# A change to a kernel

A Trainium2 kernel in raw Bass. Each change is traced through the code before it is run; then its result is given, and at the end why.

## The inputs

From the reference program:

~~~python
kernel_name = 'mk_lm_tower_d1_tok_ids256_r4_a6d926'
~~~

The reference program's inputs, by name, type and shape:

~~~text
x: int32 [8, 512]
mask_BSS_b0_1: bool [8, 512, 512]
fside_BSS_rel_dist: float32 [8, 512, 512]
L0_tok_atom_embed: float32 [100, 64]
L0_tok_neighbor_embed: float32 [100, 64]
L0_tok_w_rd: float32 [64]
L0_tok_w1: float32 [128, 64]
L0_tok_b1: float32 [64]
L0_tok_gamma: float32 [64]
L0_tok_beta: float32 [64]
L0_tok_w2: float32 [64, 64]
L0_tok_b2: float32 [64]
L0_attn_Wq_comp: float32 [64, 64]
L0_attn_Wkv_comp: float32 [64, 64]
L0_attn_Wqc: float32 [64, 48]
L0_attn_Wqr: float32 [64, 16]
L0_attn_Wkc: float32 [64, 48]
L0_attn_Wkr: float32 [64, 16]
L0_attn_Wv: float32 [64, 64]
L0_ffn_Wq_pk: float32 [64, 512]
L0_ffn_pk_keys: float32 [2, 64, 8, 32]
L0_ffn_Wq: float32 [64, 512]
L0_ffn_keys_table: float32 [32768, 64]
L0_ffn_values_table: float32 [32768, 64]
L0_ffn_Wo: float32 [512, 64]
~~~

## The kernel

This version passes the check below. Parts that the changes do not touch are left out, as marked.

~~~python
import concourse.bass as bass
from concourse import mybir
from contextlib import ExitStack
F32 = mybir.dt.float32
U32 = mybir.dt.uint32
U8 = mybir.dt.uint8
ALU = mybir.AluOpType
ACT = mybir.ActivationFunctionType
AX = mybir.AxisListType
P = 128
NB, T, D = 8, 512, 64
NT = T // P
H = 8
NK = 64
TOPK = 16
LANES = 2 * H
SLOTS = 8
EPS = 1e-5
LOW = -3.0e38
STAIR = [(0, 1, 16), (1, 1, 8), (2, 2, 5), (4, 4, 3), (8, 8, 1)]
NC = sum(na * nb for _, na, nb in STAIR)
class Phase:
    def __init__(self, plan, full, free, banks):
        self.uses, self.at = {}, {}
        self.full_sem, self.free_sem, self.banks = full, free, banks
        for step, bank in plan:
            self.at[step] = (bank, self.uses.get(bank, 0))
            self.uses[bank] = self.uses.get(bank, 0) + 1
    def bank(self, step):
        return self.banks[self.at[step][0]]
    def full(self, step):
        return self.full_sem[self.at[step][0]]
    def free(self, step):
        return self.free_sem[self.at[step][0]]
    def wait_full(self, eng, b, step):
        bank, n = self.at[step]
        eng.wait_ge(self.full_sem[bank], b * self.uses[bank] + n + 1)
    def wait_free(self, eng, b, step):
        bank, n = self.at[step]
        eng.wait_ge(self.free_sem[bank], b * self.uses[bank] + n + 1)
    def wait_room(self, eng, b, step):
        bank, n = self.at[step]
        if n:
            eng.wait_ge(self.free_sem[bank], b * self.uses[bank] + n)
    def wait_all_free(self, eng, b):
        for bank, k in self.uses.items():
            eng.wait_ge(self.free_sem[bank], b * k + k)
def attention_plan(heads, projected):
    plan = []
    for h in range(heads):
        if projected:
            plan += [(f"k{h}", "M0"), (f"q{h}", "M1")]
        plan += [(f"S{h},{i}", f"S{i % 2}") for i in range(NT)]
        plan += [(f"P{h},{i}", f"T{i % 2}") for i in range(NT)]
        plan += [(f"o{h}", "O0")]
    return plan
FRONT = ([(f"rel{j}", f"T{j % 2}") for j in range(NT)]
# ... lines 58 to 62 left out
BACK = attention_plan(H, True) + [("out", "M0")]
def tower(nc, d, out):
    ctx = ExitStack()
    with ctx:
        def sb(name, shape, dt=F32):
            return ctx.enter_context(nc.sbuf_tensor(name, shape, dt))
        def sem(name):
            return ctx.enter_context(nc.semaphore(name))
        CONST = ["ident", "noteye", "causal", "iota", "head_base", "w1", "b1", "gamma", "beta", "b2"]
        K64 = ["cosq", "sinq", "cosk", "sink", "w2", "wcomp", "wq", "wpk", "wo"]
        HIGH = ["wrd", "wk_a", "wk_b", "wv"]
# ... lines 74 to 90 left out
        tok = sb("tok", [P, NT, D])
# ... lines 92 to 96 left out
        sim = sb("sim", [P, NT, LANES * NK])
        prob = [sb(f"prob{i}", [P, T]) for i in range(2)]
        ropeA, ropeB = prob[0][0:D, :], prob[1][0:D, :]
        negmax = sb("negmax", [P, 2])
        psum = sb("psum", [P, 2])
        pinv = sb("pinv", [P, 2])
        oT = sb("oT", [D, H, T])
        best = sb("best", [P, LANES, TOPK])
        besti = sb("besti", [P, LANES, TOPK], U32)
        bestf = sb("bestf", [P, LANES, TOPK])
        cand = sb("cand", [P, H, NC])
        candi = sb("candi", [P, H, NC])
        fin = sb("fin", [P, H, TOPK])
        finp = sb("finp", [P, H, TOPK], U32)
# ... lines 111 to 114 left out
        wgt = sb("wgt", [P, NT, H * TOPK])
        rows = sb("rows", [P, SLOTS, TOPK, 2 * D])
        kv = sb("kv", [P, NT, H, 2 * D])
        lnT_cur = sb("lnT_cur", [D, T])
        tok_cur = sb("tok_cur", [P, NT, D])
        khT = [sb(f"khT{i}", [D, T]) for i in range(2)]
        qhT = [sb(f"qhT{i}", [D, T]) for i in range(2)]
        y = sb("y", [P, NT, D])
        names = ["T0", "T1", "M0", "M1", "S0", "S1", "O0", "O1"]
        banks = {n: ctx.enter_context(nc.psum_tensor(n, [P, 512], F32)) for n in names}
        front = Phase(FRONT, {n: sem("front_full_" + n) for n in names},
                      {n: sem("front_free_" + n) for n in names}, banks)
        back = Phase(BACK, {n: sem("back_full_" + n) for n in names},
                     {n: sem("back_free_" + n) for n in names}, banks)
        weights_in, rel_in, adj_in, ids_in = sem("weights_in"), sem("rel_in"), sem("adj_in"), sem("ids_in")
# ... lines 130 to 136 left out
        front_max, front_norm = sem("front_max"), sem("front_norm")
        back_max, back_norm = sem("back_max"), sem("back_norm")
        fin_ready, fin_exp = sem("fin_ready"), sem("fin_exp")
        idx_ready = sem("idx_ready")
        slot_free = sem("slot_free")
        rows_in = [sem(f"rows_in{i}") for i in range(SLOTS)]
        cur_ready = sem("cur_ready")
        y_out = sem("y_out")
        pe_holds, pool_holds, dve_holds = sem("pe_holds"), sem("pool_holds"), sem("dve_holds")
        vec = sem("vec")
        NW = 16 * len(w)
        TILES = NT * H
        block = ctx.enter_context(nc.Block())
        def hold(eng, own):
            eng.sem_inc(own, 1)
        @block.sync
        def _(sp):
            for n in w:
                dst = w[n][:, :] if n not in HIGH else w[n][D:P, :]
                sp.dma_start(dst, d[n]).then_inc(weights_in, 16)
            def load(b):
                if not isinstance(b, int):
                    front.wait_full(sp, b - 1, "rel3")
                    sp.wait_ge(emb_in, (b - 1) * 64 + 64)
                one = bass.ds(b, 1)
                sp.dma_start(ids[:, :], d["x"][one, :, :].rearrange("b p t -> p (b t)")).then_inc(ids_in, 16)
                sp.dma_start(adj[:, :, :], d["adj"][one, :, :].rearrange("b (t p) j -> p (b t) j", p=P)).then_inc(adj_in, 16)
                sp.dma_start(rel[:, :, :], d["rel"][one, :, :].rearrange("b (t p) j -> p (b t) j", p=P)).then_inc(rel_in, 16)
            def store(b):
                back.wait_free(sp, b, "out")
                one = bass.ds(b, 1)
                sp.dma_start(out[one, :, :].rearrange("b (t p) n -> p (b t) n", p=P), y[:, :, :]).then_inc(y_out, 16)
            sp.sem_inc(y_out, 16)
            load(0)
            with sp.Fori(0, NB - 1) as c:
                load(c + 1)
                store(c)
            store(NB - 1)
            sp.wait_ge(y_out, 16 * NB + 16)
        @block.gpsimd
        def _(pool):
            def gather_embeddings(b):
                pool.wait_ge(ids_in, b * 16 + 16)
                if not isinstance(b, int):
                    front.wait_full(pool, b - 1, "nbr")
                    front.wait_full(pool, b - 1, "emb")
                hold(pool, pool_holds)
                for t in range(NT):
                    pool.indirect_dma_start(emb[:, t, :], None, d["embed"], bass.IndirectOffsetOnAxis(ids[:, t:t + 1], 0)).then_inc(emb_in, 16)
            def gather_rows(c):
                for t in range(NT):
                    pool.wait_ge(idx_ready, c * NT + t + 1)
                    for h in range(H):
                        g = t * H + h
                        pool.wait_ge(slot_free, c * TILES + g + 1)
                        hold(pool, pool_holds)
                        for s in range(TOPK):
                            pool.indirect_dma_start(rows[:, g % SLOTS, s, :], None, d["table"],
                                                    bass.IndirectOffsetOnAxis(idx[:, t, h * TOPK + s:h * TOPK + s + 1], 0)).then_inc(rows_in[g % SLOTS], 16)
            gather_embeddings(0)
            with pool.Fori(0, NB - 1) as c:
                gather_embeddings(c + 1)
                gather_rows(c)
            gather_rows(NB - 1)
        @block.tensor
        def _(pe):
            mm = nc.tensor.matmul
            def transposes(ph, b, step, parts, width):
                ph.wait_room(pe, b, step)
                if width < P:
                    hold(pe, pe_holds)
                for t, a in enumerate(parts):
                    last = nc.tensor.transpose(ph.bank(step)[0:width, t * P:(t + 1) * P], a, w["ident"][:, :])
                last.then_inc(ph.full(step), 1)
            def attend(ph, b, heads, before, queries, keys, values, norm):
                order = [(h, i) for h in range(heads) for i in range(NT)]
                def scores(h, i):
                    if i == 0:
                        before(h)
                    step = f"S{h},{i}"
                    ph.wait_room(pe, b, step)
                    n = (i + 1) * P
                    mm(ph.bank(step)[:, 0:n], queries(h)[:, i * P:(i + 1) * P], keys(h)[:, 0:n],
                       start=True, stop=True).then_inc(ph.full(step), 1)
                scores(0, 0)
                for n, (h, i) in enumerate(order):
                    if n + 1 < len(order):
                        scores(*order[n + 1])
                    pe.wait_ge(norm, b * len(order) + n + 1)
                    transposes(ph, b, f"P{h},{i}", [prob[i % 2][:, k * P:(k + 1) * P] for k in range(i + 1)], P)
                    if i == NT - 1:
                        ph.wait_free(pe, b, f"P{h},{i - 1}")
                        ph.wait_free(pe, b, f"P{h},{i}")
                        ph.wait_room(pe, b, f"o{h}")
                        for k in range(NT):
                            last = mm(ph.bank(f"o{h}")[0:D, k * P:], values(h, k), probT[:, k, k * P:],
                                      start=(k == 0), stop=(k == NT - 1))
                        last.then_inc(ph.full(f"o{h}"), 1)
            def run_front(b):
# ... lines 236 to 252 left out
                front.wait_free(pe, b, "silu")
                front.wait_room(pe, b, "tok")
                for t in range(NT):
                    last = mm(front.bank("tok")[:, t * D:(t + 1) * D], actT[:, t * P:(t + 1) * P], w["w2"][:, :], start=True, stop=True)
                last.then_inc(front.full("tok"), 1)
                pe.wait_ge(ln_ready, b * 2 + 1)
                transposes(front, b, "ln1", [hid[:, t, :] for t in range(NT)], D)
                front.wait_free(pe, b, "ln1")
                front.wait_room(pe, b, "comp")
                mm(front.bank("comp")[:, :], w["wcomp"][:, :], lnT[:, :], start=True, stop=True).then_inc(front.full("comp"), 1)
                front.wait_free(pe, b, "comp")
                for step, lhs, lo in (("qA", "wq_a", 0), ("qB", "wq_b", 0), ("kA", "wk_a", D), ("kB", "wk_b", D)):
                    front.wait_room(pe, b, step)
                    hold(pe, pe_holds)
                    mm(front.bank(step)[0:D, :], w[lhs][lo:lo + D, :], compT[lo:lo + D, :], start=True, stop=True).then_inc(front.full(step), 1)
                front.wait_room(pe, b, "v")
                hold(pe, pe_holds)
# ... lines 270 to 283 left out
                for m in range(4):
                    front.wait_room(pe, b, f"qpk{m}")
                    mm(front.bank(f"qpk{m}")[:, :], w["wpk"][:, m * P:(m + 1) * P], lnT[:, :], start=True, stop=True).then_inc(front.full(f"qpk{m}"), 1)
                front.wait_free(pe, b, "qpk2")
                front.wait_free(pe, b, "qpk3")
                for t in range(NT):
                    for s in range(2):
                        front.wait_room(pe, b, f"sim{t},{s}")
                        for g in range(2):
                            m = 2 * s + g
                            last = mm(front.bank(f"sim{t},{s}")[:, g * 256:(g + 1) * 256], qpkT[:, m, t * P:(t + 1) * P],
                                      w["keys"][:, m * 256:(m + 1) * 256], start=True, stop=True)
                        last.then_inc(front.full(f"sim{t},{s}"), 1)
                front.wait_all_free(pe, b)
            def run_back(c):
                pe.wait_ge(cur_ready, c + 1)
                pe.wait_ge(slot_free, c * TILES + TILES + SLOTS)
                def before(h):
                    transposes(back, c, f"k{h}", [kv[:, t, h, :] for t in range(NT)], P)
                    back.wait_room(pe, c, f"q{h}")
                    hold(pe, pe_holds)
                    mm(back.bank(f"q{h}")[0:D, :], w["wq"][:, h * D:(h + 1) * D], lnT_cur[:, :], start=True, stop=True).then_inc(back.full(f"q{h}"), 1)
                    back.wait_free(pe, c, f"k{h}")
                    back.wait_free(pe, c, f"q{h}")
                attend(back, c, H, before, lambda h: qhT[h % 2], lambda h: khT[h % 2], lambda h, k: kv[:, k, h, D:2 * D], back_norm)
                back.wait_free(pe, c, f"o{H - 1}")
                back.wait_room(pe, c, "out")
                for t in range(NT):
                    for h in range(H):
                        last = mm(back.bank("out")[:, t * D:(t + 1) * D], oT[:, h, t * P:(t + 1) * P], w["wo"][:, h * D:(h + 1) * D],
                                  start=(h == 0), stop=(h == H - 1))
                last.then_inc(back.full("out"), 1)
                back.wait_all_free(pe, c)
            pe.wait_ge(weights_in, NW)
            run_front(0)
            with pe.Fori(0, NB - 1) as c:
                run_front(c + 1)
                run_back(c)
            run_back(NB - 1)
        @block.scalar
        def _(act):
            fn = nc.scalar.activation
            def copy(ph, b, step, dst, src, scale=1.0):
                ph.wait_full(act, b, step)
                fn(dst, src, ACT.Copy, scale=scale).then_inc(ph.free(step), 1)
            def rstd(b, n):
                act.wait_ge(var_ready, b * 3 + n + 1)
                fn(stat[:, 2, :], stat[:, 1, :], ACT.Ln).then_inc(log_done, 1)
                act.wait_ge(log_done, b * 3 + n + 1)
                fn(stat[:, 3, :], stat[:, 2, :], ACT.Exp, scale=-0.5).then_inc(rstd_ready, 1)
            def attend(ph, b, heads, before, norm_max):
                order = [(h, i) for h in range(heads) for i in range(NT)]
                def exps(n):
                    h, i = order[n]
                    if i == 0:
                        before(h)
                    if n >= 2:
                        ph.wait_full(act, b, "P%d,%d" % order[n - 2])
                    act.wait_ge(norm_max, b * len(order) + n + 1)
                    m = (i + 1) * P
                    fn(prob[i % 2][:, 0:m], ph.bank(f"S{h},{i}")[:, 0:m], ACT.Exp, bias=negmax[:, i % 2:i % 2 + 1],
                       accum_out=psum[:, i % 2:i % 2 + 1]).then_inc(ph.free(f"S{h},{i}"), 1)
                exps(0)
                for n, (h, i) in enumerate(order):
                    if n + 1 < len(order):
                        exps(n + 1)
                    step = f"P{h},{i}"
                    if i == 0 and h:
                        ph.wait_full(act, b, f"o{h - 1}")
                    copy(ph, b, step, probT[:, 0:i + 1, i * P:(i + 1) * P],
                         ph.bank(step)[:, 0:(i + 1) * P].rearrange("p (k q) -> p k q", q=P))
                    if i == NT - 1:
                        copy(ph, b, f"o{h}", oT[:, h, :], ph.bank(f"o{h}")[0:D, :])
            def run_front(b):
                for j in range(NT):
                    copy(front, b, f"rel{j}", relT[:, j, :], front.bank(f"rel{j}")[:, :])
                copy(front, b, "emb", xT[0:D, :], front.bank("emb")[0:D, :])
                copy(front, b, "nbr", xT[D:P, :], front.bank("nbr")[D:P, :], scale=w["wrd"][D:P, 0:1])
                rstd(b, 0)
                act.wait_ge(gate_in, b + 1)
                fn(gate[:, :, :], hid[:, :, :], ACT.Exp, scale=-1.0).then_inc(gate_exp, 1)
                copy(front, b, "silu", actT[:, :], front.bank("silu")[0:D, :])
                rstd(b, 1)
                copy(front, b, "ln1", lnT[:, :], front.bank("ln1")[0:D, :])
                copy(front, b, "comp", compT[:, :], front.bank("comp")[:, :])
                copy(front, b, "v", val[:, :, :], front.bank("v")[:, 0:NT * D].rearrange("p (t n) -> p t n", n=D))
                attend(front, b, 1, lambda h: None, front_max)
                rstd(b, 2)
                copy(front, b, "ln2", lnT[:, :], front.bank("ln2")[0:D, :])
                for m in range(4):
                    copy(front, b, f"qpk{m}", qpkT[:, m, :], front.bank(f"qpk{m}")[:, :])
                for t in range(NT):
                    if not isinstance(b, int):
                        act.wait_ge(fin_ready, b * NT)
                    for s in range(2):
                        copy(front, b, f"sim{t},{s}", sim[:, t, s * 512:(s + 1) * 512], front.bank(f"sim{t},{s}")[:, :])
            def fin_exps(b, t):
                act.wait_ge(fin_ready, b * NT + t + 1)
                fn(fin[:, :, :], fin[:, :, :], ACT.Exp).then_inc(fin_exp, 1)
            def keep(c):
                front.wait_free(act, c, "ln2")
                fn(lnT_cur[:, :], lnT[:, :], ACT.Copy).then_inc(cur_ready, 1)
            def run_back(c):
                def before(h):
                    copy(back, c, f"k{h}", khT[h % 2][:, :], back.bank(f"k{h}")[0:D, :])
                    copy(back, c, f"q{h}", qhT[h % 2][:, :], back.bank(f"q{h}")[0:D, :], scale=D ** -0.5)
                attend(back, c, H, before, back_max)
            act.wait_ge(weights_in, NW)
            run_front(0)
            for t in range(NT):
                fin_exps(0, t)
            with act.Fori(0, NB - 1) as c:
                keep(c)
                act.wait_ge(cur_ready, c + 1)
                run_front(c + 1)
                for t in range(NT):
                    fin_exps(c + 1, t)
                run_back(c)
            keep(NB - 1)
            run_back(NB - 1)
        @block.vector
        def _(dve):
            V = nc.vector
            steps = [0]
            def mark(ins):
                steps[0] += 1
                ins.then_inc(vec, 1)
                return steps[0]
            def wait(n):
                dve.wait_ge(vec, n)
            def done(ins):
                wait(mark(ins))
            def section_end():
                wait(steps[0])
                hold(dve, dve_holds)
                dve.sem_clear(vec)
                steps[0] = 0
            def over(a, n):
                return a.unsqueeze(len(a.shape)).to_broadcast(list(a.shape) + [n])
            def tiles(a):
                return a.unsqueeze(1).to_broadcast([P, NT, D])
            def grid(step):
                return front.bank(step)[:, 0:NT * D].rearrange("p (t n) -> p t n", n=D)
            def normalise(b, n, src, dst):
                done(V.tensor_reduce(stat[:, 0, :], src, AX.X, ALU.add))
                done(V.tensor_scalar(stat[:, 0, :], stat[:, 0, :], 1.0 / D, None, ALU.mult))
                done(V.tensor_tensor(dst, src, over(stat[:, 0, :], D), ALU.subtract))
                done(V.tensor_tensor(sq[:, :, :], dst, dst, ALU.mult))
                done(V.tensor_reduce(stat[:, 1, :], sq[:, :, :], AX.X, ALU.add))
                V.tensor_scalar(stat[:, 1, :], stat[:, 1, :], 1.0 / D, EPS, ALU.mult, ALU.add).then_inc(var_ready, 1)
                dve.wait_ge(rstd_ready, b * 3 + n + 1)
            def attend(ph, b, heads, norm_max, norm):
                order = [(h, i) for h in range(heads) for i in range(NT)]
                def maxima(n):
                    h, i = order[n]
                    step = f"S{h},{i}"
                    S = ph.bank(step)
                    ph.wait_full(dve, b, step)
                    done(V.tensor_tensor(S[:, i * P:(i + 1) * P], S[:, i * P:(i + 1) * P], w["causal"][:, :], ALU.add))
                    if n >= 2:
                        ph.wait_free(dve, b, "S%d,%d" % order[n - 2])
                    V.tensor_reduce(negmax[:, i % 2:i % 2 + 1], S[:, 0:(i + 1) * P], AX.X, ALU.max, negate=True).then_inc(norm_max, 1)
                maxima(0)
                for n, (h, i) in enumerate(order):
                    if n + 1 < len(order):
                        maxima(n + 1)
                    ph.wait_free(dve, b, f"S{h},{i}")
                    j = i % 2
                    done(V.reciprocal(pinv[:, j:j + 1], psum[:, j:j + 1]))
                    m = (i + 1) * P
                    V.tensor_scalar(prob[j][:, 0:m], prob[j][:, 0:m], pinv[:, j:j + 1], None, ALU.mult).then_inc(norm, 1)
            def run_front(b):
                dve.wait_ge(rel_in, b * 16 + 16)
                dve.wait_ge(adj_in, b * 16 + 16)
                for t in range(NT):
                    own = rel[:, t, t * P:(t + 1) * P]
                    n = mark(V.tensor_tensor(own, own, w["noteye"][:, :], ALU.mult))
                wait(n)
                for t in range(NT):
                    last = V.tensor_tensor(rel[:, t, :], rel[:, t, :], adj[:, t, :], ALU.mult)
                last.then_inc(rel_masked, 1)
                front.wait_full(dve, b, "h")
                if not isinstance(b, int):
                    front.wait_full(dve, b - 1, "ln2")
                V.tensor_tensor(gate[:, :, :], grid("h"), tiles(w["b1"][:, :]), ALU.add).then_inc(front.free("h"), 1)
                front.wait_free(dve, b, "h")
                normalise(b, 0, gate[:, :, :], hid[:, :, :])
                done(V.tensor_tensor(hid[:, :, :], hid[:, :, :], over(stat[:, 3, :], D), ALU.mult))
                done(V.tensor_tensor(hid[:, :, :], hid[:, :, :], tiles(w["gamma"][:, :]), ALU.mult))
                V.tensor_tensor(hid[:, :, :], hid[:, :, :], tiles(w["beta"][:, :]), ALU.add).then_inc(gate_in, 1)
                dve.wait_ge(gate_exp, b + 1)
                done(V.tensor_scalar(gate[:, :, :], gate[:, :, :], 1.0, None, ALU.add))
                done(V.reciprocal(gate[:, :, :], gate[:, :, :]))
                V.tensor_tensor(hid[:, :, :], hid[:, :, :], gate[:, :, :], ALU.mult).then_inc(silu_ready, 1)
                front.wait_full(dve, b, "tok")
                V.tensor_tensor(tok[:, :, :], grid("tok"), tiles(w["b2"][:, :]), ALU.add).then_inc(front.free("tok"), 1)
                front.wait_free(dve, b, "tok")
                front.wait_full(dve, b, "silu")
                normalise(b, 1, tok[:, :, :], hid[:, :, :])
                V.tensor_tensor(hid[:, :, :], hid[:, :, :], over(stat[:, 3, :], D), ALU.mult).then_inc(ln_ready, 1)
                for dst, a, s, cos, sin in ((qT, "qA", "qB", "cosq", "sinq"), (kT, "kA", "kB", "cosk", "sink")):
                    front.wait_full(dve, b, a)
                    V.tensor_tensor(ropeA[:, :], front.bank(a)[0:D, :], w[cos][:, :], ALU.mult).then_inc(front.free(a), 1)
                    front.wait_full(dve, b, s)
                    V.tensor_tensor(ropeB[:, :], front.bank(s)[0:D, :], w[sin][:, :], ALU.mult).then_inc(front.free(s), 1)
                    front.wait_free(dve, b, a)
                    front.wait_free(dve, b, s)
                    if dst is qT:
                        done(V.tensor_tensor(dst[:, :], ropeA[:, :], ropeB[:, :], ALU.add))
                    else:
                        V.tensor_tensor(dst[:, :], ropeA[:, :], ropeB[:, :], ALU.add).then_inc(qk_ready, 1)
                attend(front, b, 1, front_max, front_norm)
                front.wait_full(dve, b, "att")
                V.tensor_tensor(tok[:, :, :], grid("att"), tok[:, :, :], ALU.add).then_inc(front.free("att"), 1)
                front.wait_free(dve, b, "att")
                front.wait_full(dve, b, "ln1")
                normalise(b, 2, tok[:, :, :], hid[:, :, :])
                V.tensor_tensor(hid[:, :, :], hid[:, :, :], over(stat[:, 3, :], D), ALU.mult).then_inc(ln_ready, 1)
                section_end()
            def top(b, t):
                front.wait_free(dve, b, f"sim{t},0")
                front.wait_free(dve, b, f"sim{t},1")
                done(V.tensor_copy(fsum[:, 0, :], sim[:, t, 0:H]))
                def top16(lanes, src, vals, inds):
                    m = [mark(V.max(vals(r)[:, 0:8], src(r))) for r in range(lanes)]
                    for r in range(lanes):
                        wait(m[r])
                        n = mark(V.max_index(inds(r)[:, 0:8], vals(r)[:, 0:8], src(r)))
                        m[r] = n
                    for r in range(lanes):
                        wait(m[r])
                        m[r] = mark(V.match_replace(src(r), vals(r)[:, 0:8], src(r), LOW))
                    for r in range(lanes):
                        wait(m[r])
                        m[r] = mark(V.max(vals(r)[:, 8:16], src(r)))
                    for r in range(lanes):
                        wait(m[r])
                        m[r] = mark(V.max_index(inds(r)[:, 8:16], vals(r)[:, 8:16], src(r)))
                    wait(m[-1])
                top16(LANES, lambda r: sim[:, t, r * NK:(r + 1) * NK], lambda r: best[:, r, :], lambda r: besti[:, r, :])
                mark(V.tensor_copy(bestf[:, 0:H, :], besti[:, 0:H, :]))
                done(V.tensor_scalar(bestf[:, H:LANES, :], besti[:, H:LANES, :], float(NK), None, ALU.mult))
                at = 0
                for a, na, nb in STAIR:
                    for src, dst in ((best, cand), (bestf, candi)):
                        n = mark(V.tensor_tensor(
                            dst[:, :, at:at + na * nb].rearrange("p h (a b) -> p h a b", b=nb),
                            src[:, 0:H, a:a + na].unsqueeze(3).to_broadcast([P, H, na, nb]),
                            src[:, H:LANES, 0:nb].unsqueeze(2).to_broadcast([P, H, na, nb]), ALU.add))
                    at += na * nb
                wait(n)
                top16(H, lambda h: cand[:, h, :], lambda h: fin[:, h, :], lambda h: finp[:, h, :])
                mark(V.tensor_copy(finf[:, :, :], finp[:, :, :]))
                done(V.tensor_copy(fsum[:, 0, :], fin[:, :, 0]))
                V.tensor_tensor(fin[:, :, :], fin[:, :, :], over(fsum[:, 0, :], TOPK), ALU.subtract).then_inc(fin_ready, 1)
                for h in range(0, H, 2):
                    lane = hot[:, :, :].rearrange("p (h s) n -> p h s n", h=2)
                    done(V.tensor_tensor(hot[:, :, :], over(finf[:, h:h + 2, :].rearrange("p h s -> p (h s)"), NC),
                                         w["iota"][:, :].unsqueeze(1).to_broadcast([P, 2 * TOPK, NC]), ALU.is_equal))
                    done(V.tensor_tensor(lane, lane, candi[:, h:h + 2, :].unsqueeze(2).to_broadcast([P, 2, TOPK, NC]), ALU.mult))
                    done(V.tensor_reduce(bestf[:, h:h + 2, :].rearrange("p h s -> p (h s)"), hot[:, :, :], AX.X, ALU.add))
                V.tensor_tensor(idx[:, t, :], bestf[:, 0:H, :].rearrange("p h s -> p (h s)"), w["head_base"][:, :], ALU.add).then_inc(idx_ready, 1)
                dve.wait_ge(fin_exp, b * NT + t + 1)
                done(V.tensor_reduce(fsum[:, 0, :], fin[:, :, :], AX.X, ALU.add))
                done(V.reciprocal(fsum[:, 1, :], fsum[:, 0, :]))
                done(V.tensor_tensor(wgt[:, t, :].rearrange("p (h s) -> p h s", h=H), fin[:, :, :], over(fsum[:, 1, :], TOPK), ALU.mult))
                section_end()
            def combine(c, t):
                marks = {}
                def scale(h):
                    g = t * H + h
                    slot = rows[:, g % SLOTS, :, :]
                    dve.wait_ge(rows_in[g % SLOTS], (c * (TILES // SLOTS) + g // SLOTS + 1) * 16 * TOPK)
                    marks[h] = mark(V.tensor_tensor(slot, slot, over(wgt[:, t, h * TOPK:(h + 1) * TOPK], 2 * D), ALU.mult))
                scale(0)
                for h in range(H):
                    if h + 1 < H:
                        scale(h + 1)
                    wait(marks[h])
                    V.tensor_reduce(kv[:, t, h, :], rows[:, (t * H + h) % SLOTS, :, :].rearrange("p s n -> p n s"), AX.X, ALU.add).then_inc(slot_free, 1)
                section_end()
            def keep(c):
                mark(V.tensor_copy(tok_cur[:, :, :], tok[:, :, :]))
                section_end()
            def run_back(c):
                attend(back, c, H, back_max, back_norm)
                back.wait_full(dve, c, "out")
                dve.wait_ge(y_out, c * 16 + 16)
                V.tensor_tensor(y[:, :, :], back.bank("out")[:, 0:NT * D].rearrange("p (t n) -> p t n", n=D), tok_cur[:, :, :], ALU.add).then_inc(back.free("out"), 1)
                back.wait_free(dve, c, "out")
                section_end()
            V.memset(y[:, :, :], 0.0).then_inc(slot_free, SLOTS)
            dve.wait_ge(weights_in, NW)
            run_front(0)
            for t in range(NT):
                top(0, t)
            with dve.Fori(0, NB - 1) as c:
                keep(c)
                run_front(c + 1)
                for t in range(NT):
                    combine(c, t)
                    top(c + 1, t)
                run_back(c)
            keep(NB - 1)
            for t in range(NT):
                combine(NB - 1, t)
            run_back(NB - 1)
def kernel(**inputs):
    import numpy as np
    import concourse.bacc as bacc
    from concourse.bass_utils import run_bass_kernel_spmd as run
    f = np.float32
    a = {k: np.asarray(v) for k, v in inputs.items()}
    def rep(v):
        return np.ascontiguousarray(np.broadcast_to(v.reshape(1, -1), (P, v.size)))
    n_rope = D // 4
    rot = np.arange(n_rope) ^ 1
    half = n_rope // 2
    theta = (f(1.0) / (f(10000.0) ** (np.arange(half, dtype=f) / f(half)))).astype(f)
    angle = np.arange(T, dtype=f)[:, None] * theta[None, :]
    cos, sin = np.ones((D, T), f), np.zeros((D, T), f)
    cos[D - n_rope:] = np.repeat(np.cos(angle).T, 2, axis=0)
    sin[D - n_rope:] = np.repeat(np.sin(angle).T, 2, axis=0)
    sin[D - n_rope::2] *= f(-1.0)
    scale = f(D ** -0.5)
    pk = a["L0_ffn_pk_keys"]
    keys = np.zeros((4, P, 4, NK), f)
    for s in range(2):
        for h in range(H):
            keys[2 * s + h // 4, (h % 4) * 32:(h % 4 + 1) * 32, h % 4, :] = pk[s, :, h, :].T
    d = {
        "x": a["x"].view(np.uint32).reshape(NB, NT, P).transpose(0, 2, 1), "adj": a["mask_BSS_b0_1"], "rel": a["fside_BSS_rel_dist"],
        "embed": np.concatenate([a["L0_tok_atom_embed"], a["L0_tok_neighbor_embed"]], axis=1),
        "table": np.concatenate([a["L0_ffn_keys_table"], a["L0_ffn_values_table"]], axis=1),
        "ident": np.eye(P, dtype=f), "noteye": (1 - np.eye(P)).astype(f),
        "causal": np.triu(np.full((P, P), LOW, f), 1),
        "iota": rep(np.arange(NC, dtype=f)), "head_base": rep(np.repeat(np.arange(H, dtype=f) * NK * NK, TOPK)),
        "cosq": cos * scale, "sinq": sin * scale, "cosk": cos, "sink": sin,
        "wrd": a["L0_tok_w_rd"].reshape(D, 1), "w1": a["L0_tok_w1"], "b1": rep(a["L0_tok_b1"]),
        "gamma": rep(a["L0_tok_gamma"]), "beta": rep(a["L0_tok_beta"]), "w2": a["L0_tok_w2"], "b2": rep(a["L0_tok_b2"]),
        "wcomp": np.concatenate([a["L0_attn_Wq_comp"], a["L0_attn_Wkv_comp"]], axis=1),
        "wq_a": np.concatenate([a["L0_attn_Wqc"], a["L0_attn_Wqr"]], axis=1),
        "wq_b": np.concatenate([a["L0_attn_Wqc"], a["L0_attn_Wqr"][:, rot]], axis=1),
        "wk_a": np.concatenate([a["L0_attn_Wkc"], a["L0_attn_Wkr"]], axis=1),
        "wk_b": np.concatenate([a["L0_attn_Wkc"], a["L0_attn_Wkr"][:, rot]], axis=1),
        "wv": a["L0_attn_Wv"], "wpk": a["L0_ffn_Wq_pk"], "wq": a["L0_ffn_Wq"],
        "keys": keys.transpose(1, 0, 2, 3).reshape(P, 4 * 4 * NK),
        "wo": a["L0_ffn_Wo"].reshape(H, D, D).transpose(1, 0, 2).reshape(D, H * D),
    }
    d = {k: np.ascontiguousarray(v) for k, v in d.items()}
    nc = bacc.Bacc("TRN2", target_bir_lowering=False, num_devices=1)
    aps = {k: nc.dram_tensor("in_" + k, v.shape, mybir.dt.from_np(v.dtype), kind="ExternalInput").ap() for k, v in d.items()}
    out = nc.dram_tensor("out", (NB, T, D), F32, kind="ExternalOutput").ap()
    tower(nc, aps, out)
    r = run(nc, [{"in_" + k: v for k, v in d.items()}], core_ids=[0])
    return r.results[0]["out"]
~~~

## The check

Each version is built for the chip and then run in the instruction-level simulator with its race detector on. The run must end, and the outputs must be finite and agree with the reference within bounds. A version can fail by a data race, a semaphore race, a deadlock, NaN or inf, wrong values, a read of memory that it has not written, or a refusal by the build. The simulator fills memory that was never written with NaN and refuses most reads of bytes that still belong to an earlier tile. The race detector takes semaphore waits and drains, with what follows from them, as order. Queue order serves between TensorE's matmuls and transposes, except in the row-tile case below; on another engine it does not order a compute instruction's write after an earlier compute instruction's read, whatever the distance. It also counts as data races, when nothing orders them, two engines on one PSUM bank and 32-partition quadrant, reads included; two matmuls from different row tiles of one tiling mode into one bank and quadrant; and two Pool instructions in which different Q7 cores both read or both write the same 16 partitions, the cores being counted from each operand's start partition. A wait on an engine's compute instruction covers its earlier compute instructions. Most reads of SBUF or PSUM bytes last written under another tensor's name are refused, padding included.

## Change 1, to the kernel above

~~~diff
--- before.py
+++ after.py
@@ -18,6 +18,7 @@
 EPS = 1e-5
 LOW = -3.0e38
 STAIR = [(0, 1, 16), (1, 1, 8), (2, 2, 5), (4, 4, 3), (8, 8, 1)]
+PACE = [2, 2, 2, 3]
 NC = sum(na * nb for _, na, nb in STAIR)
 class Phase:
     def __init__(self, plan, full, free, banks):
@@ -100,7 +101,7 @@
         negmax = sb("negmax", [P, 2])
         psum = sb("psum", [P, 2])
         pinv = sb("pinv", [P, 2])
-        oT = sb("oT", [D, H, T])
+        oT = sim[0:D, :, :].rearrange("p t (a n) -> p (t a) n", n=T)
         best = sb("best", [P, LANES, TOPK])
         besti = sb("besti", [P, LANES, TOPK], U32)
         bestf = sb("bestf", [P, LANES, TOPK])
@@ -115,6 +116,7 @@
         wgt = sb("wgt", [P, NT, H * TOPK])
         rows = sb("rows", [P, SLOTS, TOPK, 2 * D])
         kv = sb("kv", [P, NT, H, 2 * D])
+        kv_cur = sb("kv_cur", [P, NT, H, 2 * D])
         lnT_cur = sb("lnT_cur", [D, T])
         tok_cur = sb("tok_cur", [P, NT, D])
         khT = [sb(f"khT{i}", [D, T]) for i in range(2)]
@@ -141,12 +143,15 @@
         slot_free = sem("slot_free")
         rows_in = [sem(f"rows_in{i}") for i in range(SLOTS)]
         cur_ready = sem("cur_ready")
+        kv_ready = sem("kv_ready")
         y_out = sem("y_out")
         pe_holds, pool_holds, dve_holds = sem("pe_holds"), sem("pool_holds"), sem("dve_holds")
         vec = sem("vec")
         NW = 16 * len(w)
         TILES = NT * H
         block = ctx.enter_context(nc.Block())
+        def is_first(b):
+            return isinstance(b, int) and b == 0
         def hold(eng, own):
             eng.sem_inc(own, 1)
         @block.sync
@@ -155,7 +160,7 @@
                 dst = w[n][:, :] if n not in HIGH else w[n][D:P, :]
                 sp.dma_start(dst, d[n]).then_inc(weights_in, 16)
             def load(b):
-                if not isinstance(b, int):
+                if not is_first(b):
                     front.wait_full(sp, b - 1, "rel3")
                     sp.wait_ge(emb_in, (b - 1) * 64 + 64)
                 one = bass.ds(b, 1)
@@ -168,16 +173,18 @@
                 sp.dma_start(out[one, :, :].rearrange("b (t p) n -> p (b t) n", p=P), y[:, :, :]).then_inc(y_out, 16)
             sp.sem_inc(y_out, 16)
             load(0)
-            with sp.Fori(0, NB - 1) as c:
+            load(1)
+            with sp.Fori(1, NB - 1) as c:
                 load(c + 1)
-                store(c)
+                store(c - 1)
+            store(NB - 2)
             store(NB - 1)
             sp.wait_ge(y_out, 16 * NB + 16)
         @block.gpsimd
         def _(pool):
             def gather_embeddings(b):
                 pool.wait_ge(ids_in, b * 16 + 16)
-                if not isinstance(b, int):
+                if not is_first(b):
                     front.wait_full(pool, b - 1, "nbr")
                     front.wait_full(pool, b - 1, "emb")
                 hold(pool, pool_holds)
@@ -297,15 +304,15 @@
                 front.wait_all_free(pe, b)
             def run_back(c):
                 pe.wait_ge(cur_ready, c + 1)
-                pe.wait_ge(slot_free, c * TILES + TILES + SLOTS)
+                pe.wait_ge(kv_ready, c + 1)
                 def before(h):
-                    transposes(back, c, f"k{h}", [kv[:, t, h, :] for t in range(NT)], P)
+                    transposes(back, c, f"k{h}", [kv_cur[:, t, h, :] for t in range(NT)], P)
                     back.wait_room(pe, c, f"q{h}")
                     hold(pe, pe_holds)
                     mm(back.bank(f"q{h}")[0:D, :], w["wq"][:, h * D:(h + 1) * D], lnT_cur[:, :], start=True, stop=True).then_inc(back.full(f"q{h}"), 1)
                     back.wait_free(pe, c, f"k{h}")
                     back.wait_free(pe, c, f"q{h}")
-                attend(back, c, H, before, lambda h: qhT[h % 2], lambda h: khT[h % 2], lambda h, k: kv[:, k, h, D:2 * D], back_norm)
+                attend(back, c, H, before, lambda h: qhT[h % 2], lambda h: khT[h % 2], lambda h, k: kv_cur[:, k, h, D:2 * D], back_norm)
                 back.wait_free(pe, c, f"o{H - 1}")
                 back.wait_room(pe, c, "out")
                 for t in range(NT):
@@ -316,9 +323,11 @@
                 back.wait_all_free(pe, c)
             pe.wait_ge(weights_in, NW)
             run_front(0)
-            with pe.Fori(0, NB - 1) as c:
+            run_front(1)
+            with pe.Fori(1, NB - 1) as c:
+                run_back(c - 1)
                 run_front(c + 1)
-                run_back(c)
+            run_back(NB - 2)
             run_back(NB - 1)
         @block.scalar
         def _(act):
@@ -331,7 +340,7 @@
                 fn(stat[:, 2, :], stat[:, 1, :], ACT.Ln).then_inc(log_done, 1)
                 act.wait_ge(log_done, b * 3 + n + 1)
                 fn(stat[:, 3, :], stat[:, 2, :], ACT.Exp, scale=-0.5).then_inc(rstd_ready, 1)
-            def attend(ph, b, heads, before, norm_max):
+            def attend(ph, b, heads, before, norm_max, scored):
                 order = [(h, i) for h in range(heads) for i in range(NT)]
                 def exps(n):
                     h, i = order[n]
@@ -353,6 +362,8 @@
                     copy(ph, b, step, probT[:, 0:i + 1, i * P:(i + 1) * P],
                          ph.bank(step)[:, 0:(i + 1) * P].rearrange("p (k q) -> p k q", q=P))
                     if i == NT - 1:
+                        if h == 0 and scored is not None:
+                            act.wait_ge(idx_ready, scored)
                         copy(ph, b, f"o{h}", oT[:, h, :], ph.bank(f"o{h}")[0:D, :])
             def run_front(b):
                 for j in range(NT):
@@ -367,14 +378,12 @@
                 copy(front, b, "ln1", lnT[:, :], front.bank("ln1")[0:D, :])
                 copy(front, b, "comp", compT[:, :], front.bank("comp")[:, :])
                 copy(front, b, "v", val[:, :, :], front.bank("v")[:, 0:NT * D].rearrange("p (t n) -> p t n", n=D))
-                attend(front, b, 1, lambda h: None, front_max)
+                attend(front, b, 1, lambda h: None, front_max, None if is_first(b) else b * NT)
                 rstd(b, 2)
                 copy(front, b, "ln2", lnT[:, :], front.bank("ln2")[0:D, :])
                 for m in range(4):
                     copy(front, b, f"qpk{m}", qpkT[:, m, :], front.bank(f"qpk{m}")[:, :])
                 for t in range(NT):
-                    if not isinstance(b, int):
-                        act.wait_ge(fin_ready, b * NT)
                     for s in range(2):
                         copy(front, b, f"sim{t},{s}", sim[:, t, s * 512:(s + 1) * 512], front.bank(f"sim{t},{s}")[:, :])
             def fin_exps(b, t):
@@ -387,19 +396,31 @@
                 def before(h):
                     copy(back, c, f"k{h}", khT[h % 2][:, :], back.bank(f"k{h}")[0:D, :])
                     copy(back, c, f"q{h}", qhT[h % 2][:, :], back.bank(f"q{h}")[0:D, :], scale=D ** -0.5)
-                attend(back, c, H, before, back_max)
+                attend(back, c, H, before, back_max, NB * NT if isinstance(c, int) and c == NB - 1 else (c + 2) * NT)
+            def keep_kv(c):
+                act.wait_ge(slot_free, c * TILES + TILES + SLOTS)
+                if not is_first(c):
+                    back.wait_full(act, c - 1, "out")
+                fn(kv_cur[:, :, :, :], kv[:, :, :, :], ACT.Copy).then_inc(kv_ready, 1)
             act.wait_ge(weights_in, NW)
+            def prepare_next(c):
+                keep(c)
+                act.wait_ge(cur_ready, c + 1)
+                run_front(c + 1)
+                for t in range(NT):
+                    fin_exps(c + 1, t)
             run_front(0)
             for t in range(NT):
                 fin_exps(0, t)
-            with act.Fori(0, NB - 1) as c:
-                keep(c)
-                act.wait_ge(cur_ready, c + 1)
-                run_front(c + 1)
-                for t in range(NT):
-                    fin_exps(c + 1, t)
-                run_back(c)
+            prepare_next(0)
+            with act.Fori(1, NB - 1) as c:
+                keep_kv(c - 1)
+                run_back(c - 1)
+                prepare_next(c)
+            keep_kv(NB - 2)
+            run_back(NB - 2)
             keep(NB - 1)
+            keep_kv(NB - 1)
             run_back(NB - 1)
         @block.vector
         def _(dve):
@@ -445,6 +466,7 @@
                     V.tensor_reduce(negmax[:, i % 2:i % 2 + 1], S[:, 0:(i + 1) * P], AX.X, ALU.max, negate=True).then_inc(norm_max, 1)
                 maxima(0)
                 for n, (h, i) in enumerate(order):
+                    yield 1
                     if n + 1 < len(order):
                         maxima(n + 1)
                     ph.wait_free(dve, b, f"S{h},{i}")
@@ -462,8 +484,9 @@
                 for t in range(NT):
                     last = V.tensor_tensor(rel[:, t, :], rel[:, t, :], adj[:, t, :], ALU.mult)
                 last.then_inc(rel_masked, 1)
+                yield 1
                 front.wait_full(dve, b, "h")
-                if not isinstance(b, int):
+                if not is_first(b):
                     front.wait_full(dve, b - 1, "ln2")
                 V.tensor_tensor(gate[:, :, :], grid("h"), tiles(w["b1"][:, :]), ALU.add).then_inc(front.free("h"), 1)
                 front.wait_free(dve, b, "h")
@@ -471,16 +494,19 @@
                 done(V.tensor_tensor(hid[:, :, :], hid[:, :, :], over(stat[:, 3, :], D), ALU.mult))
                 done(V.tensor_tensor(hid[:, :, :], hid[:, :, :], tiles(w["gamma"][:, :]), ALU.mult))
                 V.tensor_tensor(hid[:, :, :], hid[:, :, :], tiles(w["beta"][:, :]), ALU.add).then_inc(gate_in, 1)
+                yield 1
                 dve.wait_ge(gate_exp, b + 1)
                 done(V.tensor_scalar(gate[:, :, :], gate[:, :, :], 1.0, None, ALU.add))
                 done(V.reciprocal(gate[:, :, :], gate[:, :, :]))
                 V.tensor_tensor(hid[:, :, :], hid[:, :, :], gate[:, :, :], ALU.mult).then_inc(silu_ready, 1)
+                yield 1
                 front.wait_full(dve, b, "tok")
                 V.tensor_tensor(tok[:, :, :], grid("tok"), tiles(w["b2"][:, :]), ALU.add).then_inc(front.free("tok"), 1)
                 front.wait_free(dve, b, "tok")
                 front.wait_full(dve, b, "silu")
                 normalise(b, 1, tok[:, :, :], hid[:, :, :])
                 V.tensor_tensor(hid[:, :, :], hid[:, :, :], over(stat[:, 3, :], D), ALU.mult).then_inc(ln_ready, 1)
+                yield 1
                 for dst, a, s, cos, sin in ((qT, "qA", "qB", "cosq", "sinq"), (kT, "kA", "kB", "cosk", "sink")):
                     front.wait_full(dve, b, a)
                     V.tensor_tensor(ropeA[:, :], front.bank(a)[0:D, :], w[cos][:, :], ALU.mult).then_inc(front.free(a), 1)
@@ -492,24 +518,27 @@
                         done(V.tensor_tensor(dst[:, :], ropeA[:, :], ropeB[:, :], ALU.add))
                     else:
                         V.tensor_tensor(dst[:, :], ropeA[:, :], ropeB[:, :], ALU.add).then_inc(qk_ready, 1)
-                attend(front, b, 1, front_max, front_norm)
+                yield from attend(front, b, 1, front_max, front_norm)
+                yield 1
                 front.wait_full(dve, b, "att")
                 V.tensor_tensor(tok[:, :, :], grid("att"), tok[:, :, :], ALU.add).then_inc(front.free("att"), 1)
                 front.wait_free(dve, b, "att")
                 front.wait_full(dve, b, "ln1")
+                yield 1
                 normalise(b, 2, tok[:, :, :], hid[:, :, :])
                 V.tensor_tensor(hid[:, :, :], hid[:, :, :], over(stat[:, 3, :], D), ALU.mult).then_inc(ln_ready, 1)
-                section_end()
             def top(b, t):
                 front.wait_free(dve, b, f"sim{t},0")
                 front.wait_free(dve, b, f"sim{t},1")
                 done(V.tensor_copy(fsum[:, 0, :], sim[:, t, 0:H]))
                 def top16(lanes, src, vals, inds):
                     m = [mark(V.max(vals(r)[:, 0:8], src(r))) for r in range(lanes)]
+                    yield 1
                     for r in range(lanes):
                         wait(m[r])
                         n = mark(V.max_index(inds(r)[:, 0:8], vals(r)[:, 0:8], src(r)))
                         m[r] = n
+                    yield 1
                     for r in range(lanes):
                         wait(m[r])
                         m[r] = mark(V.match_replace(src(r), vals(r)[:, 0:8], src(r), LOW))
@@ -520,7 +549,7 @@
                         wait(m[r])
                         m[r] = mark(V.max_index(inds(r)[:, 8:16], vals(r)[:, 8:16], src(r)))
                     wait(m[-1])
-                top16(LANES, lambda r: sim[:, t, r * NK:(r + 1) * NK], lambda r: best[:, r, :], lambda r: besti[:, r, :])
+                yield from top16(LANES, lambda r: sim[:, t, r * NK:(r + 1) * NK], lambda r: best[:, r, :], lambda r: besti[:, r, :])
                 mark(V.tensor_copy(bestf[:, 0:H, :], besti[:, 0:H, :]))
                 done(V.tensor_scalar(bestf[:, H:LANES, :], besti[:, H:LANES, :], float(NK), None, ALU.mult))
                 at = 0
@@ -532,11 +561,12 @@
                             src[:, H:LANES, 0:nb].unsqueeze(2).to_broadcast([P, H, na, nb]), ALU.add))
                     at += na * nb
                 wait(n)
-                top16(H, lambda h: cand[:, h, :], lambda h: fin[:, h, :], lambda h: finp[:, h, :])
+                yield from top16(H, lambda h: cand[:, h, :], lambda h: fin[:, h, :], lambda h: finp[:, h, :])
                 mark(V.tensor_copy(finf[:, :, :], finp[:, :, :]))
                 done(V.tensor_copy(fsum[:, 0, :], fin[:, :, 0]))
                 V.tensor_tensor(fin[:, :, :], fin[:, :, :], over(fsum[:, 0, :], TOPK), ALU.subtract).then_inc(fin_ready, 1)
                 for h in range(0, H, 2):
+                    yield 1
                     lane = hot[:, :, :].rearrange("p (h s) n -> p h s n", h=2)
                     done(V.tensor_tensor(hot[:, :, :], over(finf[:, h:h + 2, :].rearrange("p h s -> p (h s)"), NC),
                                          w["iota"][:, :].unsqueeze(1).to_broadcast([P, 2 * TOPK, NC]), ALU.is_equal))
@@ -547,47 +577,71 @@
                 done(V.tensor_reduce(fsum[:, 0, :], fin[:, :, :], AX.X, ALU.add))
                 done(V.reciprocal(fsum[:, 1, :], fsum[:, 0, :]))
                 done(V.tensor_tensor(wgt[:, t, :].rearrange("p (h s) -> p h s", h=H), fin[:, :, :], over(fsum[:, 1, :], TOPK), ALU.mult))
-                section_end()
-            def combine(c, t):
-                marks = {}
-                def scale(h):
-                    g = t * H + h
-                    slot = rows[:, g % SLOTS, :, :]
-                    dve.wait_ge(rows_in[g % SLOTS], (c * (TILES // SLOTS) + g // SLOTS + 1) * 16 * TOPK)
-                    marks[h] = mark(V.tensor_tensor(slot, slot, over(wgt[:, t, h * TOPK:(h + 1) * TOPK], 2 * D), ALU.mult))
-                scale(0)
-                for h in range(H):
-                    if h + 1 < H:
-                        scale(h + 1)
-                    wait(marks[h])
-                    V.tensor_reduce(kv[:, t, h, :], rows[:, (t * H + h) % SLOTS, :, :].rearrange("p s n -> p n s"), AX.X, ALU.add).then_inc(slot_free, 1)
-                section_end()
+            def combine(c, g, between):
+                t, h = divmod(g, H)
+                slot = rows[:, g % SLOTS, :, :]
+                if g == 0 and not is_first(c):
+                    dve.wait_ge(kv_ready, c)
+                dve.wait_ge(rows_in[g % SLOTS], (c * (TILES // SLOTS) + g // SLOTS + 1) * 16 * TOPK)
+                n = mark(V.tensor_tensor(slot, slot, over(wgt[:, t, h * TOPK:(h + 1) * TOPK], 2 * D), ALU.mult))
+                between()
+                wait(n)
+                V.tensor_reduce(kv[:, t, h, :], slot.rearrange("p s n -> p n s"), AX.X, ALU.add).then_inc(slot_free, 1)
             def keep(c):
-                mark(V.tensor_copy(tok_cur[:, :, :], tok[:, :, :]))
-                section_end()
+                done(V.tensor_copy(tok_cur[:, :, :], tok[:, :, :]))
             def run_back(c):
-                attend(back, c, H, back_max, back_norm)
+                yield from attend(back, c, H, back_max, back_norm)
+                yield 1
                 back.wait_full(dve, c, "out")
                 dve.wait_ge(y_out, c * 16 + 16)
                 V.tensor_tensor(y[:, :, :], back.bank("out")[:, 0:NT * D].rearrange("p (t n) -> p t n", n=D), tok_cur[:, :, :], ALU.add).then_inc(back.free("out"), 1)
                 back.wait_free(dve, c, "out")
+            def prepare_next(c):
+                keep(c)
+                yield from run_front(c + 1)
+            def weave(c, others, tops, pace):
+                left = list(enumerate(tops))
+                def step(g):
+                    if next(others, None) is not None:
+                        return
+                    while left and g >= (left[0][0] + 1) * H:
+                        if next(left[0][1], None) is not None:
+                            return
+                        left.pop(0)
+                for g in range(TILES):
+                    def between():
+                        for _ in range(pace(g)):
+                            step(g)
+                    combine(c, g, between)
+                while left:
+                    step(TILES)
+                assert next(others, None) is None
                 section_end()
-            V.memset(y[:, :, :], 0.0).then_inc(slot_free, SLOTS)
-            dve.wait_ge(weights_in, NW)
-            run_front(0)
-            for t in range(NT):
-                top(0, t)
-            with dve.Fori(0, NB - 1) as c:
-                keep(c)
-                run_front(c + 1)
-                for t in range(NT):
-                    combine(c, t)
-                    top(c + 1, t)
-                run_back(c)
-            keep(NB - 1)
-            for t in range(NT):
-                combine(NB - 1, t)
-            run_back(NB - 1)
+            def run(*parts):
+                for part in parts:
+                    yield from part
+            def body(c, first, final):
+                tops = [] if final else [top(c + 1, t) for t in range(NT)]
+                if first:
+                    others = run(top(0, 1), top(0, 2), top(0, 3), prepare_next(c))
+                elif final:
+                    others = run_back(c - 1)
+                else:
+                    others = run(run_back(c - 1), prepare_next(c))
+                weave(c, others, tops, lambda g: PACE[g // H])
+                if final:
+                    keep(c)
+                    section_end()
+            for _ in run(run_front(0), top(0, 0)):
+                pass
+            section_end()
+            body(0, True, False)
+            with dve.Fori(1, NB - 1) as c:
+                body(c, False, False)
+            body(NB - 1, False, True)
+            for _ in run_back(NB - 1):
+                pass
+            section_end()
 def kernel(**inputs):
     import numpy as np
     import concourse.bacc as bacc
~~~

### Trace

1. Hunks in order.
- `PACE` is a new Python list.
- `oT` becomes a view of `sim`, partitions 0 to 63.
- `kv_cur` [P, 4, 8, 128] is new SBUF, and `kv_ready` a new semaphore. `is_first` replaces the `isinstance` tests.
- SP: loads 0 and 1 run up front; the loop starts at 1 and stores `c - 1`.
- Pool: only the test in `gather_embeddings` changes.
- PE: `run_back` waits `kv_ready` and reads `kv_cur`; its order is front 0, front 1, then back(c-1), front(c+1).
- ACT: a `scored` wait on `idx_ready`, the removed `fin_ready` wait in the sim copies, `keep_kv`, and `prepare_next`.
- DVE: sections become generators; `combine` handles one g; `weave`, `run` and `body` are new. The top-level DVE sequence is replaced, including its first two lines.

2. Is the `oT` view well formed? `sim` is [128, 4, 1024]. Splitting 1024 into a=2, n=512 gives (t a)=8=H, so `oT[:, h, :]` is `sim[0:64, h//2, (h%2)*512:...]`. Both accesses use the name `sim`, so the tensor-name rule is met.

3. Can an `oT` copy overwrite scores that `top` still needs? For front 1, `scored` is 4, so all four `top(0,t)` have signalled. For back(c-1), `(c + 2) * NT` is evaluated with c-1: at loop c=1 it is 8, which covers top(0) and top(1). For back 6 and back 7 it is 32. Each `idx_ready` increment comes after `wait(m[-1])` on the sim reads. `act.wait_ge(idx_ready, scored)` closes this.

4. Does the removed `fin_ready` wait leave the sim copies open? ACT has waited `idx_ready` >= b*4 in the same front before the `sim` copies. The PE reads of `oT` are followed by `front.wait_full(dve, b, "att")` and later ln2 steps. The att matmul itself is in the omitted PE part; the deciding line there is not shown. For the back readers, front(c+1) comes after back(c-1) on PE, and ACT waits for front results that PE issues after `back.wait_all_free(pe, c)`.

5. Is `kv_cur` protected? `keep_kv(0)` waits `slot_free` >= 0+32+8=40, meant as 32 combines plus 8 initial credits. Later calls wait for the previous `out`. At loop c=1, the argument c-1 is a register expression, so `is_first` is false and the wait is for batch -1: -uses + (uses-1) + 1 = 0, which is already met. `combine(c, 0)` waits `kv_ready` >= c before rewriting `kv`. These close if the 8 credits exist.

6. Do the woven generators keep their data dependencies? `top` has 2+2+4=8 yields. In body 0, g=0..7 makes 16 steps: step 9 finishes top(0,1), before g=8 needs its `wgt`. Step 17, in g=8, finishes top(0,2), before g=16. Step 25, in g=12, finishes top(0,3), before g=24. For next-batch tops, `g >= (left[0][0] + 1) * H` starts tile 0 no earlier than g=8, after gathers 0..7 were waited, so `idx[:, 0]` and `wgt[:, 0]` are no longer in use. The `others` finish before `tops` start, so the scratch tiles are not interleaved. The `vec` numbers held across a yield stay valid, because `section_end` runs only after both lists are drained.

7. Who supplies the initial values of the semaphores now? The old DVE program began with:
`V.memset(y[:, :, :], 0.0).then_inc(slot_free, SLOTS)`
`dve.wait_ge(weights_in, NW)`
Both lines carry a minus sign. The replacement begins with `for _ in run(run_front(0), top(0, 0)):`. Neither line appears among the plus lines. As a check, counting the last DVE hunk's surviving lines gives 71, the figure in its header, so no line is hidden there.

8. Consequence for `slot_free`: its only remaining increment is in `combine`. Pool in batch 0, g=0 executes `pool.wait_ge(slot_free, c * TILES + g + 1)`, that is >= 1. DVE `combine(0, 0)` first waits `rows_in[0]` >= 256, which only the gathers behind that Pool wait can supply. The value stays 0, and Pool and DVE wait on each other for ever. The declarations left out elsewhere cannot supply it, since an engine program would have to. This hang is certain if the run reaches it.

9. Consequence for `weights_in`: DVE `run_front(0)` is fully printed. It waits `rel_in` >= 16 and `adj_in` >= 16, then runs `V.tensor_tensor(own, own, w["noteye"][:, :], ALU.mult)`. `noteye` is in CONST and is written by SP's `sp.dma_start(dst, d[n]).then_inc(weights_in, 16)`. Does anything else order that write before the read? PE and ACT still wait for `weights_in`, but DVE has waited for neither of them at this point. Its first PE-derived wait is for "h", which comes after `last.then_inc(rel_masked, 1)`.

10. Could the `rel_in` wait stand for the earlier weight DMAs of the same SP queue? The Trainium skill's DMA page says that completion is not FIFO per issuing engine, and that a dependent access must wait for the DMA's own completion semaphore. `rel_in` and `adj_in` count other transfers. The read of `noteye` may therefore race with its load.

11. Later DVE reads of `b1`, `gamma` and `causal` come after waits on PE results, and PE waited for `weights_in`. These are ordered transitively, which leaves `noteye` in batch 0 as the access in doubt.

12. Weighing. The hang and the possible race both come from the same deleted pair of lines. The `noteye` read is in the first DVE arithmetic instructions, before any top-k. The `slot_free` hang comes only after front 0 and top(0,0). A race there would be met first. If the detector credited the later DMA's semaphore with the earlier loads of that queue, the hang would be what shows. The forecast is a data race on `noteye`, with deadlock as the alternative.

Verdict before the run: it fails with a data race (chance of passing: 2 in 100).

### Result

The version deadlocked.

~~~text
DeadlockException: Deadlock detected!
simulate(): machine quiescent with 42 timeline(s) still parked — deadlock:
  core 0 I-11536: parked on SemWait { wait: SyncWait { sync_type: semaphore, id: 101, ant_name: Some("front_full_T1"), wait_mode: sem_ge_reg, wait_value: None, wait_reg: Some("SP_tmp_94") }, receive_overhead_ns: 0 }
  core 0 I-195: parked on SemWait { wait: SyncWait { sync_type: semaphore, id: 153, ant_name: Some("slot_free"), wait_mode: sem_ge_reg, wait_value: None, wait_reg: Some("Pool_tmp_192") }, receive_overhead_ns: 8 }
  core 0 I-3641: parked on SemWait { wait: SyncWait { sync_type: semaphore, id: 137, ant_name: Some("rel_masked"), wait_mode: sem_ge_imm, wait_value: Some(2), wait_reg: None }, receive_overhead_ns: 29 }
~~~

## Trying a fix

Step 8 found this fault: Pool's line (I-195) waits on `slot_free`, whose initial `SLOTS` credits were deleted. PE's wait for `rel_masked` at 2 and SP's for `front_full_T1` follow from the stopped DVE. Step 9's missing `weights_in` wait is restored with the credits.

~~~diff
--- before.py
+++ after.py
@@ -633,4 +633,6 @@
                     keep(c)
                     section_end()
+            V.memset(y[:, :, :], 0.0).then_inc(slot_free, SLOTS)
+            dve.wait_ge(weights_in, NW)
             for _ in run(run_front(0), top(0, 0)):
                 pass
~~~

The memset gives Pool eight credits and makes the copy wait of 40 equal to 8 plus 32 combines. The weight wait orders the `noteye` read. SBUF use is unchanged. The woven loop beyond `combine(0, 0)` has not run yet, so a race there could have been hidden; the printed waits on `kv_ready`, `idx_ready` and `rows_in` appear to close the reuses, including `oT` inside `sim`. A pass is likely. Chance of passing: 88 in 100.

The patched version passed the check.

The run confirms that the two restored lines close the deadlock and that nothing behind it fails the check; the patched version was not run on a chip. The patch cures the fault and gives up no part of the change. No run tested `dve.wait_ge(weights_in, NW)` alone, so its need is not proven by them. That PE is the engine waiting for `rel_masked` rests on left-out lines and is likely.

## Why change 1 failed

The deciding rule comes from the code: a wait ends only if some engine supplies its increment without first needing what lies behind that wait. Before the change, the memset's `SLOTS` credits let Pool start gathering before any `combine`. The memset alone breaks the cycle; the `weights_in` wait orders the weight reads. A chip would hang too, since the missing credits have no other source.

The trace in hindsight. Step 12 went wrong. Step 8 had the real cause, but step 12 ranked the `noteye` read first because it comes earlier in the program. Step 10 tested that read only against the chip's DMA rule, that completion is not FIFO per issuing engine. The run reported no race. The message shows Pool at `slot_free`, which by step 12 comes only after front 0 and top(0,0), so the read had been executed and the detector let it pass, likely by crediting the later loads' semaphores as step 12 supposed. Step 12 ranked the hang second, although step 8 had shown that it is certain on every schedule.

On the chip, by the skill's DMA page, each SDMA engine's increment lands only after that engine's earlier writes, and the 128-partition `noteye`, `rel` and `adj` loads each use all 16 engines, so the waits on `rel_in` and `adj_in` cover this read there too; this was not run. The patched version does not depend on this, because the `weights_in` wait is back.

To carry over. When an engine's top-level program is rewritten, list each initial semaphore credit and start-up wait in the removed lines, and find in the new code either the same line or what now does its work. When forecasting what the check will report, give a certain hang more weight than a race that the check may not report; both still need mending.
